# Turn schedule for the front PSUM banks, the hot-table split, and the order of grams and MLP layers, rewritten around shared step lists

A Trainium2 kernel in raw Bass, reviewed for correctness before it was run.

## The reference

~~~python
import numpy as np
import jax
import jax.numpy as jnp
def _softmax(x, axis=-1):
    return jax.nn.softmax(x, axis=axis)
def _gelu(x):
    return jax.nn.gelu(x, approximate=True)
def _silu(x):
    return jax.nn.silu(x)
def _sigmoid(x):
    return jax.nn.sigmoid(x)
def _layernorm(x, axis=-1, eps=1e-05):
    m = jnp.mean(x, axis=axis, keepdims=True)
    v = jnp.var(x, axis=axis, keepdims=True)
    return (x - m) / jnp.sqrt(v + eps)
def _scatter_add(tgt, idx, src, axis=0):
    return tgt.at[idx].add(src)
def _segment_sum(src, seg, n):
    return jax.ops.segment_sum(src, seg, n)
kernel_name = 'mk_dlrm_tower_d1_rec_r8_2a03e6'
def setup_inputs(seed: int=0):
    np.random.seed(seed)
    _w = jnp.asarray
    def _rec_inputs():
        import jax
        import jax.numpy as jnp
        _tk = jax.random.key(seed)
        ids = jnp.stack([jax.random.randint(jax.random.fold_in(_tk, 200 + f), (2048,), 0, v, jnp.int32) for f, v in enumerate([1000, 1000, 125000, 1000, 12500, 1250, 1000, 12500, 1000, 1000, 1250, 1250, 1000, 1000, 1250, 1000, 1250, 1000, 1000, 1250, 1250, 12500, 1250, 1000, 12500, 1000])], axis=1)
        tbl_0 = 0.05 * jax.random.normal(jax.random.fold_in(_tk, 500 + 0), (1000, 128), jnp.float32)
        tbl_1 = 0.05 * jax.random.normal(jax.random.fold_in(_tk, 500 + 1), (1000, 128), jnp.float32)
        tbl_2 = 0.05 * jax.random.normal(jax.random.fold_in(_tk, 500 + 2), (125000, 128), jnp.float32)
        tbl_3 = 0.05 * jax.random.normal(jax.random.fold_in(_tk, 500 + 3), (1000, 128), jnp.float32)
        tbl_4 = 0.05 * jax.random.normal(jax.random.fold_in(_tk, 500 + 4), (12500, 128), jnp.float32)
        tbl_5 = 0.05 * jax.random.normal(jax.random.fold_in(_tk, 500 + 5), (1250, 128), jnp.float32)
        tbl_6 = 0.05 * jax.random.normal(jax.random.fold_in(_tk, 500 + 6), (1000, 128), jnp.float32)
        tbl_7 = 0.05 * jax.random.normal(jax.random.fold_in(_tk, 500 + 7), (12500, 128), jnp.float32)
        tbl_8 = 0.05 * jax.random.normal(jax.random.fold_in(_tk, 500 + 8), (1000, 128), jnp.float32)
        tbl_9 = 0.05 * jax.random.normal(jax.random.fold_in(_tk, 500 + 9), (1000, 128), jnp.float32)
        tbl_10 = 0.05 * jax.random.normal(jax.random.fold_in(_tk, 500 + 10), (1250, 128), jnp.float32)
        tbl_11 = 0.05 * jax.random.normal(jax.random.fold_in(_tk, 500 + 11), (1250, 128), jnp.float32)
        tbl_12 = 0.05 * jax.random.normal(jax.random.fold_in(_tk, 500 + 12), (1000, 128), jnp.float32)
        tbl_13 = 0.05 * jax.random.normal(jax.random.fold_in(_tk, 500 + 13), (1000, 128), jnp.float32)
        tbl_14 = 0.05 * jax.random.normal(jax.random.fold_in(_tk, 500 + 14), (1250, 128), jnp.float32)
        tbl_15 = 0.05 * jax.random.normal(jax.random.fold_in(_tk, 500 + 15), (1000, 128), jnp.float32)
        tbl_16 = 0.05 * jax.random.normal(jax.random.fold_in(_tk, 500 + 16), (1250, 128), jnp.float32)
        tbl_17 = 0.05 * jax.random.normal(jax.random.fold_in(_tk, 500 + 17), (1000, 128), jnp.float32)
        tbl_18 = 0.05 * jax.random.normal(jax.random.fold_in(_tk, 500 + 18), (1000, 128), jnp.float32)
        tbl_19 = 0.05 * jax.random.normal(jax.random.fold_in(_tk, 500 + 19), (1250, 128), jnp.float32)
        tbl_20 = 0.05 * jax.random.normal(jax.random.fold_in(_tk, 500 + 20), (1250, 128), jnp.float32)
        tbl_21 = 0.05 * jax.random.normal(jax.random.fold_in(_tk, 500 + 21), (12500, 128), jnp.float32)
        tbl_22 = 0.05 * jax.random.normal(jax.random.fold_in(_tk, 500 + 22), (1250, 128), jnp.float32)
        tbl_23 = 0.05 * jax.random.normal(jax.random.fold_in(_tk, 500 + 23), (1000, 128), jnp.float32)
        tbl_24 = 0.05 * jax.random.normal(jax.random.fold_in(_tk, 500 + 24), (12500, 128), jnp.float32)
        tbl_25 = 0.05 * jax.random.normal(jax.random.fold_in(_tk, 500 + 25), (1000, 128), jnp.float32)
        _rk = jax.random.fold_in(_tk, 7)
        r_dense_features = 7.22013e-05 + 1.00017 * jax.random.normal(jax.random.fold_in(_rk, 101), (2048, 128), jnp.float32)
        W_top1 = 0.0456912 * jax.random.normal(jax.random.fold_in(_tk, 801), (479, 512), jnp.float32)
        W_top2 = 0.0441942 * jax.random.normal(jax.random.fold_in(_tk, 802), (512, 256), jnp.float32)
        W_top3 = 0.0625 * jax.random.normal(jax.random.fold_in(_tk, 803), (256, 1), jnp.float32)
        b_top1 = jnp.zeros((512,), jnp.float32)
        b_top2 = jnp.zeros((256,), jnp.float32)
        return (r_dense_features, ids, tbl_0, tbl_1, tbl_2, tbl_3, tbl_4, tbl_5, tbl_6, tbl_7, tbl_8, tbl_9, tbl_10, tbl_11, tbl_12, tbl_13, tbl_14, tbl_15, tbl_16, tbl_17, tbl_18, tbl_19, tbl_20, tbl_21, tbl_22, tbl_23, tbl_24, tbl_25, W_top1, b_top1, W_top2, b_top2, W_top3)
    r_dense_features, ids, tbl_0, tbl_1, tbl_2, tbl_3, tbl_4, tbl_5, tbl_6, tbl_7, tbl_8, tbl_9, tbl_10, tbl_11, tbl_12, tbl_13, tbl_14, tbl_15, tbl_16, tbl_17, tbl_18, tbl_19, tbl_20, tbl_21, tbl_22, tbl_23, tbl_24, tbl_25, W_top1, b_top1, W_top2, b_top2, W_top3 = _rec_inputs()
    def _L0_rec_setup():
        import jax, jax.numpy as jnp
        import numpy as np
        FEATURE_NUM = 27
        key = jax.random.key(seed)
        k1, k2 = jax.random.split(key)
        B, N, D = (8192, FEATURE_NUM - 1, 128)
        dense_features = jax.random.normal(k1, (B, D), dtype=jnp.float32)
        sparse_features = jax.random.normal(k2, (B, N, D), dtype=jnp.float32)
        return {'dense_features': dense_features, 'sparse_features': sparse_features}
    _L0_rec_all = _L0_rec_setup()
    _L0_rec_in = {k: v for k, v in _L0_rec_all.items() if k in ()}
    del _L0_rec_all
    return {'r_dense_features': r_dense_features, 'ids': ids, 'tbl_0': tbl_0, 'tbl_1': tbl_1, 'tbl_2': tbl_2, 'tbl_3': tbl_3, 'tbl_4': tbl_4, 'tbl_5': tbl_5, 'tbl_6': tbl_6, 'tbl_7': tbl_7, 'tbl_8': tbl_8, 'tbl_9': tbl_9, 'tbl_10': tbl_10, 'tbl_11': tbl_11, 'tbl_12': tbl_12, 'tbl_13': tbl_13, 'tbl_14': tbl_14, 'tbl_15': tbl_15, 'tbl_16': tbl_16, 'tbl_17': tbl_17, 'tbl_18': tbl_18, 'tbl_19': tbl_19, 'tbl_20': tbl_20, 'tbl_21': tbl_21, 'tbl_22': tbl_22, 'tbl_23': tbl_23, 'tbl_24': tbl_24, 'tbl_25': tbl_25, 'W_top1': W_top1, 'b_top1': b_top1, 'W_top2': W_top2, 'b_top2': b_top2, 'W_top3': W_top3}
def reference(r_dense_features, ids, tbl_0, tbl_1, tbl_2, tbl_3, tbl_4, tbl_5, tbl_6, tbl_7, tbl_8, tbl_9, tbl_10, tbl_11, tbl_12, tbl_13, tbl_14, tbl_15, tbl_16, tbl_17, tbl_18, tbl_19, tbl_20, tbl_21, tbl_22, tbl_23, tbl_24, tbl_25, W_top1, b_top1, W_top2, b_top2, W_top3):
    import jax
    import jax.numpy as jnp
    def _L0_rec_ref(dense_features, sparse_features):
        import jax, jax.numpy as jnp
        import numpy as np
        FEATURE_NUM = 27
        combined = jnp.concatenate([dense_features[:, None, :], sparse_features], axis=1)
        interactions = jnp.einsum('bfd,bgd->bfg', combined, combined)
        iu, ju = jnp.triu_indices(FEATURE_NUM, k=1)
        return interactions[:, iu, ju]
    e = jnp.stack([tbl_0[ids[:, 0]], tbl_1[ids[:, 1]], tbl_2[ids[:, 2]], tbl_3[ids[:, 3]], tbl_4[ids[:, 4]], tbl_5[ids[:, 5]], tbl_6[ids[:, 6]], tbl_7[ids[:, 7]], tbl_8[ids[:, 8]], tbl_9[ids[:, 9]], tbl_10[ids[:, 10]], tbl_11[ids[:, 11]], tbl_12[ids[:, 12]], tbl_13[ids[:, 13]], tbl_14[ids[:, 14]], tbl_15[ids[:, 15]], tbl_16[ids[:, 16]], tbl_17[ids[:, 17]], tbl_18[ids[:, 18]], tbl_19[ids[:, 19]], tbl_20[ids[:, 20]], tbl_21[ids[:, 21]], tbl_22[ids[:, 22]], tbl_23[ids[:, 23]], tbl_24[ids[:, 24]], tbl_25[ids[:, 25]]], axis=1)
    z = _L0_rec_ref(r_dense_features, e)
    z = z.reshape(z.shape[0], -1)
    h = jnp.concatenate([z, r_dense_features], axis=1)
    h = jnp.maximum(h @ W_top1 + b_top1, 0.0)
    h = jnp.maximum(h @ W_top2 + b_top2, 0.0)
    y = h @ W_top3
    return y
_drawn_inputs = setup_inputs
def setup_inputs(seed=0):
    import zlib
    import numpy as np
    out = dict(_drawn_inputs(seed))
    spreads = {'b_top1': (0.0, 0.1), 'b_top2': (0.0, 0.1)}
    factors = {}
    for name, (base, spread) in spreads.items():
        noise = np.random.default_rng([zlib.crc32(name.encode()), seed]).standard_normal(out[name].shape)
        drawn = base * np.exp(spread * noise) if base else spread * noise
        out[name] = jnp.asarray(drawn.astype(out[name].dtype))
    for name, factor in factors.items():
        out[name] = (out[name] * factor).astype(out[name].dtype)
    return out
~~~

## The kernel before

This version passed the check below.

~~~python
import concourse.bass as bass
from concourse import mybir
from contextlib import ExitStack
NUM_HOT = 8
def dlrm_tower(nc, ids, dense, tables, ident, hot_ids, hot_tables, hot_rows, pick, w1, b1, w2, b2, w3, out):
    fp32 = mybir.dt.float32
    fp32r = mybir.dt.float32r
    fp16 = mybir.dt.float16
    i32 = mybir.dt.int32
    ALU = mybir.AluOpType
    ACT = mybir.ActivationFunctionType
    P = 128
    TURNS = ids.shape[0] // 2
    NC = len(tables)
    NH = len(hot_tables)
    NR = NC + 1
    NF = NR + NH
    D = dense.shape[2]
    NJ = NF - 1
    HALF_K = 16
    SB = 2 * P
    HP_ROWS, HC = hot_rows.shape
    SLOTS = 4
    N1, N2 = w1.shape[1], w2.shape[1]
    C1, C2 = N1 // P, N2 // P
    PIECES, FILL = pair_pieces(NF)
    ZC = len(FILL)
    GROUPS = (NR + 3) // 4
    FRONT = NH // 2 + GROUPS
    GATHERED = 16 * NC
    MOVED = 16 * len(PIECES)
    RELUS = C1 + C2
    assert NH % SLOTS == 0 and C1 == 4 and C2 == 2 and NR + NH == 27
    ctx = ExitStack()
    with ctx:
        def sb(name, shape, dt=fp32):
            return ctx.enter_context(nc.sbuf_tensor(name, shape, dt))
        def sem(name):
            return ctx.enter_context(nc.semaphore(name))
        idx = [sb(f"idx{t}", [P, NC], i32) for t in range(2)]
        rows = [sb(f"rows{t}", [P, NR, D]) for t in range(2)]
        feats = sb("feats", [D, 2, P, NF])
        denseT = sb("denseT", [D, 4, 2, 32])
        gram = sb("gram", [P, NJ * SB])
        pairs = sb("pairs", [P, ZC, SB])
        h1 = sb("h1", [P, C1, SB])
        h2 = sb("h2", [P, C2, SB])
        y = sb("y", [1, TURNS * SB])
        ident_sb = sb("ident_sb", [P, P])
        w1_sb = sb("w1_sb", [P, ZC + 1, N1])
        w2_sb = sb("w2_sb", [P, C1, N2])
        w3_sb = sb("w3_sb", [P, C2])
        b1_sb = sb("b1_sb", [P, C1])
        b2_sb = sb("b2_sb", [P, C2])
        hot_hi = sb("hot_hi", [P, NH, HC, D], fp32r)
        hot_lo = sb("hot_lo", [P, NH, HC, D], fp32r)
        onehot = [sb(f"onehot{n}", [P, HC, SB], fp32r) for n in range(SLOTS)]
        hot_rows_sb = sb("hot_rows_sb", [P, HC])
        hot_ids_sb = sb("hot_ids_sb", [NH, TURNS * SB], fp16)
        pick_sb = sb("pick_sb", [NH, NH, P], fp16)
        raw = [gram[0:HP_ROWS, n * HC * D:(n + 1) * HC * D] for n in range(SLOTS)]
        raw_ids = gram[0:NH, SLOTS * HC * D:SLOTS * HC * D + TURNS * SB].bitcast(i32)
        psum = ctx.enter_context(nc.psum_tensor("psum", [P, 8, 512], fp32))
        FP, GP, HP, IP = (0, 1), (2, 3), (4, 5), (6, 7)
        idx_in = [sem(f"idx_in{t}") for t in range(2)]
        dense_in = [sem(f"dense_in{t}") for t in range(2)]
        gathered = [sem(f"gathered{t}") for t in range(2)]
        raw_in = [sem(f"raw_in{n}") for n in range(SLOTS)]
        ids_in = sem("ids_in")
        consts_in = sem("consts_in")
        weights_in = sem("weights_in")
        hot_split = sem("hot_split")
        ids_cast = sem("ids_cast")
        spread = sem("spread")
        compared = sem("compared")
        front = [sem(f"front{b}") for b in range(2)]
        front_out = [sem(f"front_out{b}") for b in range(2)]
        gram_done = [sem(f"gram_done{h}") for h in range(2)]
        gram_out = [sem(f"gram_out{h}") for h in range(2)]
        pairs_in = sem("pairs_in")
        mlp_a = sem("mlp_a")
        mlp_b = sem("mlp_b")
        relu_out = sem("relu_out")
        dense_out = sem("dense_out")
        y_out = sem("y_out")
        stored = sem("stored")
        tile_begun = sem("tile_begun")
        block = ctx.enter_context(nc.Block())
        def front_use(t, g):
            n = NH + GROUPS * t + g
            return n % 2, n // 2 + 1
        def wait_transposed(eng, s, t):
            b, n = front_use(t, GROUPS - 1)
            eng.wait_ge(front[b], FRONT * s + n)
        def copy_rows(eng, copy, bank, s):
            for t in range(2):
                for g in range(GROUPS):
                    w = min(4, NR - 4 * g)
                    b, n = front_use(t, g)
                    if b != bank:
                        continue
                    eng.wait_ge(front[b], FRONT * s + n)
                    copy(feats[:, t, :, 4 * g:4 * g + w],
                         psum[:, FP[b], 0:w * P].rearrange("d (f n) -> d n f", f=w)).then_inc(front_out[b], 1)
        def copy_gram(eng, copy, h, s, t, first):
            dst = gram[0:NJ, :].rearrange("i (j s t h k) -> i j s t h k", j=NJ, s=4, t=2, h=2)
            if t == 0 and not first:
                eng.wait_ge(pairs_in, MOVED * s)
            eng.wait_ge(gram_done[h], 2 * s + t + 1)
            for q in range(4):
                copy(dst[:, :, q, t, h, :],
                     psum[32 * q:32 * q + NJ, GP[h], 0:HALF_K * NJ].rearrange(
                         "i (k j) -> i j k", j=NJ)).then_inc(gram_out[h], 1)
        @block.sync
        def _(sp):
            def load_tiles(s):
                for t in range(2):
                    sp.wait_ge(gathered[t], GATHERED * s)
                    sp.dma_start(idx[t][:, :], ids[2 * s + t, :, :]).then_inc(idx_in[t], 16)
                for t in range(2):
                    wait_transposed(sp, s - 1, t)
                    sp.dma_start(rows[t][:, 0, :], dense[2 * s + t, :, :]).then_inc(dense_in[t], 16)
            def move_pairs(s):
                for h in range(2):
                    sp.wait_ge(gram_out[h], 8 * (s + 1))
                for c, p0, n, j0, w in PIECES:
                    sp.dma_start(pairs[p0:p0 + n * w, c, :],
                                 gram[0:n, (j0 - 1) * SB:(j0 - 1 + w) * SB].rearrange(
                                     "i (j b) -> i j b", j=w)).then_inc(pairs_in, 16)
            for t in range(2):
                sp.dma_start(idx[t][:, :], ids[t, :, :]).then_inc(idx_in[t], 16)
            sp.dma_start(raw_ids, hot_ids).then_inc(ids_in, 16)
            sp.dma_start(pick_sb[:, :, :], pick).then_inc(consts_in, 16)
            sp.dma_start(hot_rows_sb[0:HP_ROWS, :], hot_rows).then_inc(consts_in, 16)
            sp.dma_start(ident_sb[:, :], ident).then_inc(consts_in, 16)
            for f in range(NH):
                if f >= SLOTS:
                    sp.wait_ge(hot_split, 2 * (f - SLOTS + 1))
                sp.dma_start(raw[f % SLOTS], hot_tables[f].rearrange("(p c) d -> p (c d)", c=HC)
                             ).then_inc(raw_in[f % SLOTS], 16)
                if f == SLOTS - 1:
                    for t in range(2):
                        sp.dma_start(rows[t][:, 0, :], dense[t, :, :]).then_inc(dense_in[t], 16)
                    sp.dma_start(w1_sb[:, :, :], w1.rearrange("(c p) n -> p c n", p=P)).then_inc(weights_in, 16)
                    sp.dma_start(w2_sb[:, :, :], w2.rearrange("(c p) n -> p c n", p=P)).then_inc(weights_in, 16)
                    sp.dma_start(w3_sb[:, :], w3).then_inc(weights_in, 16)
                    sp.dma_start(b1_sb[:, :], b1).then_inc(weights_in, 16)
                    sp.dma_start(b2_sb[:, :], b2).then_inc(weights_in, 16)
            with sp.Fori(1, TURNS) as s:
                load_tiles(s)
                move_pairs(s - 1)
            move_pairs(TURNS - 1)
            sp.wait_ge(y_out, TURNS)
            sp.dma_start(out, y[:, :]).then_inc(stored, 16)
            sp.wait_ge(stored, 16)
        @block.gpsimd
        def _(pool):
            def turn(s, first):
                for t in range(2):
                    pool.wait_ge(idx_in[t], 16 * (s + 1))
                    if not first:
                        wait_transposed(pool, s - 1, t)
                    pool.sem_inc(tile_begun, 1)
                    for f in range(NC):
                        pool.indirect_dma_start(
                            out=rows[t][:, f + 1, :], out_offset=None, in_=tables[f],
                            in_offset=bass.IndirectOffsetOnAxis(ap=idx[t][:, f:f + 1], axis=0),
                        ).then_inc(gathered[t], 16)
            turn(0, True)
            with pool.Fori(1, TURNS) as s:
                turn(s, False)
        @block.vector
        def _(dve):
            def compare(s, f, first):
                dve.wait_ge(spread, NH * s + f - f % 2 + 2)
                if f >= SLOTS:
                    dve.wait_ge(front[f % 2], FRONT * s + (f - SLOTS) // 2 + 1)
                elif not first:
                    dve.wait_ge(front[f % 2], FRONT * (s - 1) + (f + NH - SLOTS) // 2 + 1)
                ids_b = psum[0:HP_ROWS, IP[f // 2 % 2], (f % 2) * SB:(f % 2 + 1) * SB]
                nc.vector.tensor_tensor(
                    onehot[f % SLOTS][0:HP_ROWS, :, :],
                    ids_b.rearrange("p (o b) -> p o b", o=1).to_broadcast([HP_ROWS, HC, SB]),
                    hot_rows_sb[0:HP_ROWS, :].rearrange("p (c o) -> p c o", o=1).to_broadcast(
                        [HP_ROWS, HC, SB]),
                    ALU.is_equal).then_inc(compared, 1)
            def copy(o, x):
                return nc.vector.tensor_copy(o, x)
            def turn(s, first, last):
                for f in range(SLOTS, NH):
                    compare(s, f, first)
                copy_rows(dve, copy, 1, s)
                copy_gram(dve, copy, 1, s, 0, first)
                if not last:
                    for f in range(0, SLOTS // 2):
                        compare(s + 1, f, False)
                copy_gram(dve, copy, 1, s, 1, first)
                if not last:
                    for f in range(SLOTS // 2, SLOTS):
                        compare(s + 1, f, False)
            def split(f):
                dve.wait_ge(raw_in[f % SLOTS], 16 * (f // SLOTS + 1))
                hi, lo = (x[0:HP_ROWS, f, :, :].rearrange("p c d -> p (c d)") for x in (hot_hi, hot_lo))
                nc.vector.tensor_copy(hi, raw[f % SLOTS]).then_inc(hot_split, 1)
                dve.wait_ge(hot_split, 2 * f + 1)
                nc.vector.tensor_tensor(lo, raw[f % SLOTS], hi.bitcast(fp32), ALU.subtract).then_inc(hot_split, 1)
            dve.wait_ge(ids_in, 16)
            nc.vector.tensor_copy(hot_ids_sb[:, :], raw_ids).then_inc(ids_cast, 1)
            dve.wait_ge(consts_in, 16 * 3)
            for f in range(NH):
                split(f)
                if f >= SLOTS:
                    compare(0, f - SLOTS, True)
            turn(0, True, False)
            with dve.Fori(1, TURNS - 1) as s:
                turn(s, False, False)
            turn(TURNS - 1, False, True)
        @block.scalar
        def _(act):
            def copy(o, x):
                return nc.scalar.activation(o, x, ACT.Copy)
            def copy_hot(s, f):
                act.wait_ge(front[f % 2], FRONT * s + f // 2 + 1)
                copy(feats[:, :, :, NR + f].rearrange("d t n -> d (t n)"),
                     psum[:, FP[f % 2], 0:SB]).then_inc(front_out[f % 2], 1)
            def copy_dense(s):
                for t in range(2):
                    b, n = front_use(t, 0)
                    act.wait_ge(front_out[b], FRONT * s + n)
                copy(denseT[:, :, :, :], feats[:, :, :, 0].rearrange("d t (s k) -> d s t k", s=4)
                     ).then_inc(dense_out, 1)
            def relu(dst, bias, bank, chunks):
                for n, c in enumerate(chunks):
                    nc.scalar.activation(dst[:, c, :], psum[:, bank, n * SB:(n + 1) * SB], ACT.Relu,
                                         bias=bias[:, c:c + 1]).then_inc(relu_out, 1)
            def layer1a(s):
                act.wait_ge(mlp_a, 2 * s + 1)
                relu(h1, b1_sb, HP[0], (0, 1))
            def layer1b(s):
                act.wait_ge(mlp_b, 2 * s + 1)
                relu(h1, b1_sb, HP[1], (2, 3))
            def layer2(s):
                act.wait_ge(mlp_a, 2 * s + 2)
                relu(h2, b2_sb, HP[0], (0, 1))
            def layer3(s):
                act.wait_ge(mlp_b, 2 * s + 2)
                copy(y[:, bass.ds(s * SB, SB)], psum[0:1, HP[1], 0:SB]).then_inc(y_out, 1)
            def turn(s, first):
                for f in range(NH):
                    copy_hot(s, f)
                copy_rows(act, copy, 0, s)
                copy_gram(act, copy, 0, s, 0, first)
                if not first:
                    layer1a(s - 1)
                    layer1b(s - 1)
                copy_dense(s)
                copy_gram(act, copy, 0, s, 1, first)
                if not first:
                    layer2(s - 1)
                    layer3(s - 1)
            act.wait_ge(weights_in, 16 * 5)
            turn(0, True)
            with act.Fori(1, TURNS) as s:
                turn(s, False)
            for layer in (layer1a, layer1b, layer2, layer3):
                layer(TURNS - 1)
        @block.tensor
        def _(pe):
            def spread_ids(s, f):
                nc.tensor.matmul(psum[0:HP_ROWS, IP[f // 2 % 2], (f % 2) * SB:(f % 2 + 1) * SB],
                                 pick_sb[:, f, 0:HP_ROWS], hot_ids_sb[:, bass.ds(s * SB, SB)],
                                 start=True, stop=True).then_inc(spread, 1)
            def hot(s, f, first, last_turn):
                pe.wait_ge(compared, NH * s + f + 1)
                if first:
                    pe.wait_ge(hot_split, 2 * f + 2)
                b, n = f % 2, f // 2
                if not (first and n == 0):
                    pe.wait_ge(front_out[b], FRONT * s + n)
                for part in (hot_hi, hot_lo):
                    for c in range(HC):
                        last = nc.tensor.matmul(psum[:, FP[b], 0:SB], part[0:HP_ROWS, f, c, :],
                                                onehot[f % SLOTS][0:HP_ROWS, c, :],
                                                start=(part is hot_hi and c == 0),
                                                stop=(part is hot_lo and c == HC - 1))
                last.then_inc(front[b], 1)
                if f % 2 == 1:
                    for n in (f + 3, f + 4):
                        if n < NH:
                            spread_ids(s, n)
                        elif not last_turn:
                            spread_ids(s + 1, n - NH)
            def transposes(s, t):
                pe.wait_ge(dense_in[t], 16 * (s + 1))
                pe.wait_ge(gathered[t], GATHERED * (s + 1))
                for g in range(GROUPS):
                    b, n = front_use(t, g)
                    pe.wait_ge(front_out[b], FRONT * s + n - 1)
                    for f in range(4 * g, min(4 * g + 4, NR)):
                        last = nc.tensor.transpose(psum[:, FP[b], (f - 4 * g) * P:(f - 4 * g + 1) * P],
                                                   rows[t][:, f, :], ident_sb[:, :])
                    last.then_inc(front[b], 1)
            def grams(s, t, h, first):
                if h == 0:
                    for g in (GROUPS - 2, GROUPS - 1):
                        b, n = front_use(t, g)
                        pe.wait_ge(front_out[b], FRONT * s + n)
                if not (first and t == 0):
                    pe.wait_ge(gram_out[h], 4 * (2 * s + t))
                for k in range(HALF_K):
                    for q in range(4):
                        n = 32 * q + HALF_K * h + k
                        last = nc.tensor.matmul(psum[32 * q:32 * q + NJ, GP[h], k * NJ:(k + 1) * NJ],
                                                feats[:, t, n, 0:NJ], feats[:, t, n, 1:NF],
                                                start=True, stop=True)
                last.then_inc(gram_done[h], 1)
            def layer1(half, done):
                for c in (2 * half, 2 * half + 1):
                    o = psum[:, HP[half], (c % 2) * SB:(c % 2 + 1) * SB]
                    nc.tensor.matmul(o, w1_sb[:, ZC, c * P:(c + 1) * P],
                                     denseT[:, :, :, :].rearrange("d s t k -> d (s t k)"),
                                     start=True, stop=False)
                    for z in range(ZC):
                        last = nc.tensor.matmul(o, w1_sb[0:FILL[z], z, c * P:(c + 1) * P],
                                                pairs[0:FILL[z], z, :], start=False, stop=(z == ZC - 1))
                last.then_inc(done, 1)
            def layer1a(s):
                pe.wait_ge(pairs_in, MOVED * (s + 1))
                pe.wait_ge(dense_out, s + 1)
                if not (isinstance(s, int) and s == 0):
                    pe.wait_ge(relu_out, RELUS * s)
                layer1(0, mlp_a)
            def layer1b(s):
                if not (isinstance(s, int) and s == 0):
                    pe.wait_ge(y_out, s)
                layer1(1, mlp_b)
            def layer2(s):
                pe.wait_ge(relu_out, RELUS * s + C1)
                for m in range(C2):
                    for c in range(C1):
                        last = nc.tensor.matmul(psum[:, HP[0], m * SB:(m + 1) * SB],
                                                w2_sb[:, c, m * P:(m + 1) * P], h1[:, c, :],
                                                start=(c == 0), stop=(c == C1 - 1))
                last.then_inc(mlp_a, 1)
            def layer3(s):
                pe.wait_ge(relu_out, RELUS * (s + 1))
                for m in range(C2):
                    last = nc.tensor.matmul(psum[0:1, HP[1], 0:SB], w3_sb[:, m:m + 1], h2[:, m, :],
                                            start=(m == 0), stop=(m == C2 - 1))
                last.then_inc(mlp_b, 1)
            def turn(s, first, last_turn):
                for f in range(NH):
                    hot(s, f, first, last_turn)
                for t in range(2):
                    transposes(s, t)
                layers = (layer1a, layer1b, layer2, layer3)
                for n in range(4):
                    grams(s, n // 2, n % 2, first)
                    if not first:
                        layers[n](s - 1)
            pe.wait_ge(consts_in, 16 * 3)
            pe.wait_ge(ids_cast, 1)
            for f in range(4):
                spread_ids(0, f)
            turn(0, True, False)
            pe.wait_ge(weights_in, 16 * 5)
            with pe.Fori(1, TURNS - 1) as s:
                turn(s, False, False)
            turn(TURNS - 1, False, True)
            for layer in (layer1a, layer1b, layer2, layer3):
                layer(TURNS - 1)
def pair_pieces(nf):
    sizes, top = [], nf - 1
    while top > 0:
        w = min(3, top)
        sizes.append((top, top - w + 1, w))
        top -= w
    fill, pieces = [], []
    for n, j0, w in sizes:
        c = next((c for c, x in enumerate(fill) if x + n * w <= 128), None)
        if c is None:
            c = len(fill)
            fill.append(0)
        pieces.append((c, fill[c], n, j0, w))
        fill[c] += n * w
    return pieces, fill
def kernel(**inputs):
    import numpy as np
    import concourse.bacc as bacc
    from concourse.bass_utils import run_bass_kernel_spmd
    ids = np.asarray(inputs["ids"])
    dense = np.asarray(inputs["r_dense_features"])
    w1 = np.asarray(inputs["W_top1"])
    tables = [np.asarray(inputs[f"tbl_{f}"]) for f in range(ids.shape[1])]
    batch, d = dense.shape
    nf = len(tables) + 1
    hot = [f for f, x in enumerate(tables) if x.shape[0] == 1000][:NUM_HOT]
    cold = [f for f in range(len(tables)) if f not in hot]
    order = [0] + [f + 1 for f in cold + hot]
    def by_tile(a):
        return a.reshape(batch // 256, 4, 2, 32, -1).transpose(0, 2, 1, 3, 4).reshape(batch // 128, 128, -1)
    pieces, fill = pair_pieces(nf)
    rows = np.full((len(fill) + 1, 128), -1)
    row_of = {(i, j): n for n, (i, j) in enumerate(zip(*np.triu_indices(nf, 1)))}
    for c, p0, n, j0, w in pieces:
        for i in range(n):
            for j in range(j0, j0 + w):
                if i < j:
                    rows[c, p0 + w * i + j - j0] = row_of[tuple(sorted((order[i], order[j])))]
    rows[-1, :d] = len(row_of) + np.arange(d)
    padded = np.concatenate([w1, np.zeros((1, w1.shape[1]), w1.dtype)])
    by_tiles = by_tile(ids)
    arrays = {
        "ids": by_tiles[:, :, cold],
        "dense": by_tile(dense),
        "ident": np.eye(128, dtype=np.float32),
        "hot_ids": by_tiles[:, :, hot].transpose(2, 0, 1).reshape(len(hot), batch),
        "hot_rows": np.arange(1000, dtype=np.float32).reshape(125, 8),
        "pick": np.repeat(np.eye(len(hot), dtype=np.float16)[:, :, None], 128, axis=2),
        "w1": padded[rows.ravel()],
        "b1": np.asarray(inputs["b_top1"]).reshape(-1, 128).T,
        "w2": np.asarray(inputs["W_top2"]),
        "b2": np.asarray(inputs["b_top2"]).reshape(-1, 128).T,
        "w3": np.asarray(inputs["W_top3"]).reshape(-1, 128).T,
    }
    for f, x in enumerate(tables):
        arrays[f"table{f}"] = x
    arrays = {k: np.ascontiguousarray(v) for k, v in arrays.items()}
    nc = bacc.Bacc("TRN2", target_bir_lowering=False, num_devices=1)
    ap = {k: nc.dram_tensor(k, v.shape, mybir.dt.from_np(v.dtype), kind="ExternalInput").ap()
          for k, v in arrays.items()}
    out = nc.dram_tensor("out", (1, batch), mybir.dt.float32, kind="ExternalOutput").ap()
    dlrm_tower(nc, ap["ids"], ap["dense"], [ap[f"table{f}"] for f in cold], ap["ident"], ap["hot_ids"],
               [ap[f"table{f}"] for f in hot], ap["hot_rows"], ap["pick"],
               ap["w1"], ap["b1"], ap["w2"], ap["b2"], ap["w3"], out)
    r = run_bass_kernel_spmd(nc, [arrays], core_ids=[0])
    return r.results[0]["out"].reshape(batch, 1)
~~~

## The change

The kernel computes pairwise feature interactions and a three-layer MLP for a recommendation tower, with eight small tables looked up by one-hot matmul and the rest gathered. The change puts each turn's order into step lists (`FRONTS`, `TILE1`, `STEPS`, `LAST_STEPS`) that the tensor and scalar engines both walk. Transposes of tile 0 now sit between hot lookups, and tile-1 work sits between grams and MLP layers. All front-bank evacuation moves to the scalar engine, which also rounds the hot tables to fp32r. The vector engine is left with the one cast of the hot ids, residuals, compares and half the gram copies.

~~~diff
--- before.py
+++ after.py
@@ -25,13 +25,21 @@
     C1, C2 = N1 // P, N2 // P
     PIECES, FILL = pair_pieces(NF)
     ZC = len(FILL)
     GROUPS = (NR + 3) // 4
-    FRONT = NH // 2 + GROUPS
     GATHERED = 16 * NC
     MOVED = 16 * len(PIECES)
     RELUS = C1 + C2
-    assert NH % SLOTS == 0 and C1 == 4 and C2 == 2 and NR + NH == 27
+    assert NH == 8 and SLOTS == 4 and GROUPS == 5 and C1 == 4 and C2 == 2 and NR + NH == 27
+    FRONTS = [("hot", 0), ("hot", 1), ("hot", 2), ("hot", 3), ("rows", 0, 0), ("hot", 4), ("rows", 0, 1),
+              ("hot", 5), ("rows", 0, 2), ("hot", 6), ("rows", 0, 3), ("hot", 7), ("rows", 0, 4)]
+    TILE1 = [("rows", 1, g) for g in range(GROUPS)]
+    FRONT = (len(FRONTS) + GROUPS) // 2
+    STEPS = (FRONTS + TILE1[:2] + [("gram", 0, 0)] + TILE1[2:4] + [("layer", "1a")] + TILE1[4:]
+             + [("gram", 0, 1), ("layer", "1b"), ("dense",), ("gram", 1, 0), ("layer", "2"),
+                ("gram", 1, 1), ("layer", "3")])
+    LAST_STEPS = (FRONTS + [("gram", 0, 0), ("layer", "1a"), ("gram", 0, 1), ("layer", "1b"),
+                            ("layer", "2"), ("layer", "3")] + TILE1 + [("gram", 1, 0), ("gram", 1, 1), ("dense",)])
     ctx = ExitStack()
     with ctx:
         def sb(name, shape, dt=fp32):
             return ctx.enter_context(nc.sbuf_tensor(name, shape, dt))
@@ -68,8 +76,9 @@
         raw_in = [sem(f"raw_in{n}") for n in range(SLOTS)]
         ids_in = sem("ids_in")
         consts_in = sem("consts_in")
         weights_in = sem("weights_in")
+        hot_rounded = sem("hot_rounded")
         hot_split = sem("hot_split")
         ids_cast = sem("ids_cast")
         spread = sem("spread")
         compared = sem("compared")
@@ -85,24 +94,16 @@
         y_out = sem("y_out")
         stored = sem("stored")
         tile_begun = sem("tile_begun")
         block = ctx.enter_context(nc.Block())
-        def front_use(t, g):
-            n = NH + GROUPS * t + g
+        def front_use(*use):
+            n = (FRONTS + TILE1).index(use)
             return n % 2, n // 2 + 1
+        def wait_front(eng, sems, s, *use):
+            b, n = front_use(*use)
+            eng.wait_ge(sems[b], FRONT * s + n)
         def wait_transposed(eng, s, t):
-            b, n = front_use(t, GROUPS - 1)
-            eng.wait_ge(front[b], FRONT * s + n)
-        def copy_rows(eng, copy, bank, s):
-            for t in range(2):
-                for g in range(GROUPS):
-                    w = min(4, NR - 4 * g)
-                    b, n = front_use(t, g)
-                    if b != bank:
-                        continue
-                    eng.wait_ge(front[b], FRONT * s + n)
-                    copy(feats[:, t, :, 4 * g:4 * g + w],
-                         psum[:, FP[b], 0:w * P].rearrange("d (f n) -> d n f", f=w)).then_inc(front_out[b], 1)
+            wait_front(eng, front, s, "rows", t, GROUPS - 1)
         def copy_gram(eng, copy, h, s, t, first):
             dst = gram[0:NJ, :].rearrange("i (j s t h k) -> i j s t h k", j=NJ, s=4, t=2, h=2)
             if t == 0 and not first:
                 eng.wait_ge(pairs_in, MOVED * s)
@@ -134,9 +135,9 @@
             sp.dma_start(hot_rows_sb[0:HP_ROWS, :], hot_rows).then_inc(consts_in, 16)
             sp.dma_start(ident_sb[:, :], ident).then_inc(consts_in, 16)
             for f in range(NH):
                 if f >= SLOTS:
-                    sp.wait_ge(hot_split, 2 * (f - SLOTS + 1))
+                    sp.wait_ge(hot_split, f - SLOTS + 1)
                 sp.dma_start(raw[f % SLOTS], hot_tables[f].rearrange("(p c) d -> p (c d)", c=HC)
                              ).then_inc(raw_in[f % SLOTS], 16)
                 if f == SLOTS - 1:
                     for t in range(2):
@@ -173,11 +174,11 @@
         def _(dve):
             def compare(s, f, first):
                 dve.wait_ge(spread, NH * s + f - f % 2 + 2)
                 if f >= SLOTS:
-                    dve.wait_ge(front[f % 2], FRONT * s + (f - SLOTS) // 2 + 1)
+                    wait_front(dve, front, s, "hot", f - SLOTS)
                 elif not first:
-                    dve.wait_ge(front[f % 2], FRONT * (s - 1) + (f + NH - SLOTS) // 2 + 1)
+                    wait_front(dve, front, s - 1, "hot", f + NH - SLOTS)
                 ids_b = psum[0:HP_ROWS, IP[f // 2 % 2], (f % 2) * SB:(f % 2 + 1) * SB]
                 nc.vector.tensor_tensor(
                     onehot[f % SLOTS][0:HP_ROWS, :, :],
                     ids_b.rearrange("p (o b) -> p o b", o=1).to_broadcast([HP_ROWS, HC, SB]),
@@ -185,49 +186,54 @@
                         [HP_ROWS, HC, SB]),
                     ALU.is_equal).then_inc(compared, 1)
             def copy(o, x):
                 return nc.vector.tensor_copy(o, x)
+            def rest(f):
+                dve.wait_ge(hot_rounded, f + 1)
+                nc.vector.tensor_tensor(hot_lo[0:HP_ROWS, f, :, :].rearrange("p c d -> p (c d)"), raw[f % SLOTS],
+                                        hot_hi[0:HP_ROWS, f, :, :].rearrange("p c d -> p (c d)").bitcast(fp32),
+                                        ALU.subtract).then_inc(hot_split, 1)
             def turn(s, first, last):
                 for f in range(SLOTS, NH):
+                    if first:
+                        rest(f)
                     compare(s, f, first)
-                copy_rows(dve, copy, 1, s)
-                copy_gram(dve, copy, 1, s, 0, first)
-                if not last:
-                    for f in range(0, SLOTS // 2):
-                        compare(s + 1, f, False)
-                copy_gram(dve, copy, 1, s, 1, first)
-                if not last:
-                    for f in range(SLOTS // 2, SLOTS):
-                        compare(s + 1, f, False)
-            def split(f):
-                dve.wait_ge(raw_in[f % SLOTS], 16 * (f // SLOTS + 1))
-                hi, lo = (x[0:HP_ROWS, f, :, :].rearrange("p c d -> p (c d)") for x in (hot_hi, hot_lo))
-                nc.vector.tensor_copy(hi, raw[f % SLOTS]).then_inc(hot_split, 1)
-                dve.wait_ge(hot_split, 2 * f + 1)
-                nc.vector.tensor_tensor(lo, raw[f % SLOTS], hi.bitcast(fp32), ALU.subtract).then_inc(hot_split, 1)
+                for t in range(2):
+                    if not last:
+                        for f in (2 * t, 2 * t + 1):
+                            compare(s + 1, f, False)
+                    copy_gram(dve, copy, 1, s, t, first)
             dve.wait_ge(ids_in, 16)
             nc.vector.tensor_copy(hot_ids_sb[:, :], raw_ids).then_inc(ids_cast, 1)
             dve.wait_ge(consts_in, 16 * 3)
-            for f in range(NH):
-                split(f)
-                if f >= SLOTS:
-                    compare(0, f - SLOTS, True)
+            for f in range(SLOTS):
+                rest(f)
+                compare(0, f, True)
             turn(0, True, False)
             with dve.Fori(1, TURNS - 1) as s:
                 turn(s, False, False)
             turn(TURNS - 1, False, True)
         @block.scalar
         def _(act):
             def copy(o, x):
                 return nc.scalar.activation(o, x, ACT.Copy)
+            def round_hot(f):
+                act.wait_ge(raw_in[f % SLOTS], 16 * (f // SLOTS + 1))
+                copy(hot_hi[0:HP_ROWS, f, :, :].rearrange("p c d -> p (c d)"), raw[f % SLOTS]).then_inc(hot_rounded, 1)
             def copy_hot(s, f):
-                act.wait_ge(front[f % 2], FRONT * s + f // 2 + 1)
+                b, n = front_use("hot", f)
+                act.wait_ge(front[b], FRONT * s + n)
                 copy(feats[:, :, :, NR + f].rearrange("d t n -> d (t n)"),
-                     psum[:, FP[f % 2], 0:SB]).then_inc(front_out[f % 2], 1)
+                     psum[:, FP[b], 0:SB]).then_inc(front_out[b], 1)
+            def copy_rows(s, t, g):
+                w = min(4, NR - 4 * g)
+                b, n = front_use("rows", t, g)
+                act.wait_ge(front[b], FRONT * s + n)
+                copy(feats[:, t, :, 4 * g:4 * g + w],
+                     psum[:, FP[b], 0:w * P].rearrange("d (f n) -> d n f", f=w)).then_inc(front_out[b], 1)
             def copy_dense(s):
                 for t in range(2):
-                    b, n = front_use(t, 0)
-                    act.wait_ge(front_out[b], FRONT * s + n)
+                    wait_front(act, front_out, s, "rows", t, 0)
                 copy(denseT[:, :, :, :], feats[:, :, :, 0].rearrange("d t (s k) -> d s t k", s=4)
                      ).then_inc(dense_out, 1)
             def relu(dst, bias, bank, chunks):
                 for n, c in enumerate(chunks):
@@ -244,26 +250,31 @@
                 relu(h2, b2_sb, HP[0], (0, 1))
             def layer3(s):
                 act.wait_ge(mlp_b, 2 * s + 2)
                 copy(y[:, bass.ds(s * SB, SB)], psum[0:1, HP[1], 0:SB]).then_inc(y_out, 1)
-            def turn(s, first):
-                for f in range(NH):
-                    copy_hot(s, f)
-                copy_rows(act, copy, 0, s)
-                copy_gram(act, copy, 0, s, 0, first)
-                if not first:
-                    layer1a(s - 1)
-                    layer1b(s - 1)
-                copy_dense(s)
-                copy_gram(act, copy, 0, s, 1, first)
-                if not first:
-                    layer2(s - 1)
-                    layer3(s - 1)
+            layers = {"1a": layer1a, "1b": layer1b, "2": layer2, "3": layer3}
+            def turn(s, steps, first):
+                for kind, *n in steps:
+                    if kind == "hot":
+                        if first and n[0] >= SLOTS - 1 and n[0] < NH - 1:
+                            round_hot(n[0] + 1)
+                        copy_hot(s, *n)
+                    elif kind == "rows":
+                        copy_rows(s, *n)
+                    elif kind == "gram" and n[1] == 0:
+                        copy_gram(act, copy, 0, s, n[0], first)
+                    elif kind == "dense":
+                        copy_dense(s)
+                    elif kind == "layer" and not first:
+                        layers[n[0]](s - 1)
+            for f in range(SLOTS):
+                round_hot(f)
             act.wait_ge(weights_in, 16 * 5)
-            turn(0, True)
-            with act.Fori(1, TURNS) as s:
-                turn(s, False)
-            for layer in (layer1a, layer1b, layer2, layer3):
+            turn(0, STEPS, True)
+            with act.Fori(1, TURNS - 1) as s:
+                turn(s, STEPS, False)
+            turn(TURNS - 1, LAST_STEPS, False)
+            for layer in layers.values():
                 layer(TURNS - 1)
         @block.tensor
         def _(pe):
             def spread_ids(s, f):
@@ -272,12 +283,12 @@
                                  start=True, stop=True).then_inc(spread, 1)
             def hot(s, f, first, last_turn):
                 pe.wait_ge(compared, NH * s + f + 1)
                 if first:
-                    pe.wait_ge(hot_split, 2 * f + 2)
-                b, n = f % 2, f // 2
-                if not (first and n == 0):
-                    pe.wait_ge(front_out[b], FRONT * s + n)
+                    pe.wait_ge(hot_split, f + 1)
+                b, n = front_use("hot", f)
+                if not (first and n == 1):
+                    pe.wait_ge(front_out[b], FRONT * s + n - 1)
                 for part in (hot_hi, hot_lo):
                     for c in range(HC):
                         last = nc.tensor.matmul(psum[:, FP[b], 0:SB], part[0:HP_ROWS, f, c, :],
                                                 onehot[f % SLOTS][0:HP_ROWS, c, :],
@@ -289,23 +300,22 @@
                         if n < NH:
                             spread_ids(s, n)
                         elif not last_turn:
                             spread_ids(s + 1, n - NH)
-            def transposes(s, t):
-                pe.wait_ge(dense_in[t], 16 * (s + 1))
-                pe.wait_ge(gathered[t], GATHERED * (s + 1))
-                for g in range(GROUPS):
-                    b, n = front_use(t, g)
-                    pe.wait_ge(front_out[b], FRONT * s + n - 1)
-                    for f in range(4 * g, min(4 * g + 4, NR)):
-                        last = nc.tensor.transpose(psum[:, FP[b], (f - 4 * g) * P:(f - 4 * g + 1) * P],
-                                                   rows[t][:, f, :], ident_sb[:, :])
-                    last.then_inc(front[b], 1)
+            def transposes(s, t, g):
+                if g == 0:
+                    pe.wait_ge(dense_in[t], 16 * (s + 1))
+                    pe.wait_ge(gathered[t], GATHERED * (s + 1))
+                b, n = front_use("rows", t, g)
+                pe.wait_ge(front_out[b], FRONT * s + n - 1)
+                for f in range(4 * g, min(4 * g + 4, NR)):
+                    last = nc.tensor.transpose(psum[:, FP[b], (f - 4 * g) * P:(f - 4 * g + 1) * P],
+                                               rows[t][:, f, :], ident_sb[:, :])
+                last.then_inc(front[b], 1)
             def grams(s, t, h, first):
                 if h == 0:
-                    for g in (GROUPS - 2, GROUPS - 1):
-                        b, n = front_use(t, g)
-                        pe.wait_ge(front_out[b], FRONT * s + n)
+                    wait_front(pe, front_out, s, "rows", t, GROUPS - 1)
+                    wait_front(pe, front_out, s, *(("hot", NH - 1) if t == 0 else ("rows", 1, GROUPS - 2)))
                 if not (first and t == 0):
                     pe.wait_ge(gram_out[h], 4 * (2 * s + t))
                 for k in range(HALF_K):
                     for q in range(4):
@@ -347,28 +357,29 @@
                 for m in range(C2):
                     last = nc.tensor.matmul(psum[0:1, HP[1], 0:SB], w3_sb[:, m:m + 1], h2[:, m, :],
                                             start=(m == 0), stop=(m == C2 - 1))
                 last.then_inc(mlp_b, 1)
-            def turn(s, first, last_turn):
-                for f in range(NH):
-                    hot(s, f, first, last_turn)
-                for t in range(2):
-                    transposes(s, t)
-                layers = (layer1a, layer1b, layer2, layer3)
-                for n in range(4):
-                    grams(s, n // 2, n % 2, first)
-                    if not first:
-                        layers[n](s - 1)
+            layers = {"1a": layer1a, "1b": layer1b, "2": layer2, "3": layer3}
+            def turn(s, steps, first, last_turn):
+                for kind, *n in steps:
+                    if kind == "hot":
+                        hot(s, *n, first, last_turn)
+                    elif kind == "rows":
+                        transposes(s, *n)
+                    elif kind == "gram":
+                        grams(s, *n, first)
+                    elif kind == "layer" and not first:
+                        layers[n[0]](s - 1)
             pe.wait_ge(consts_in, 16 * 3)
             pe.wait_ge(ids_cast, 1)
             for f in range(4):
                 spread_ids(0, f)
-            turn(0, True, False)
+            turn(0, STEPS, True, False)
             pe.wait_ge(weights_in, 16 * 5)
             with pe.Fori(1, TURNS - 1) as s:
-                turn(s, False, False)
-            turn(TURNS - 1, False, True)
-            for layer in (layer1a, layer1b, layer2, layer3):
+                turn(s, STEPS, False, False)
+            turn(TURNS - 1, LAST_STEPS, False, True)
+            for layer in layers.values():
                 layer(TURNS - 1)
 def pair_pieces(nf):
     sizes, top = [], nf - 1
     while top > 0:
~~~

## The check

The check is the build for the chip, then a run in the instruction-level simulator with its race detector on. The run must end, and the outputs must be finite and agree with the reference within bounds. The ways it can end:

A. it passes
B. a data race: two accesses to the same memory (SBUF, PSUM or DRAM) that nothing orders, a PSUM bank conflict among them
C. a semaphore race: a wait that different increments can meet, or an increment or clear that is not ordered with a wait and can change what the wait sees
D. deadlock or hang: instructions wait on each other for ever, whether the build finds the cycle, the simulator stops, or the run times out
E. NaN or inf turns up in an output or on the way
F. wrong values: finite, but they differ from the reference by more than the check allows
G. a read of memory that was never written or still holds another tile's data, or an access out of bounds
H. the build refuses the kernel: no space, an operand or instruction that the hardware rules do not allow, or a check of the builder such as low-precision accumulation
I. the chip stops the program with an error

## The review, before the run

Sizes: 8 turns, `NR`=19, `NH`=8, `GROUPS`=5. `FRONTS` has 13 uses and `TILE1` has 5, so `FRONT` is 9 per bank.

**Front banks 0 and 1.** Alternating the 18 uses gives these sequences:
- Bank 0: hot0, hot2, rows00 to rows04, rows11, rows13. That is nine.
- Bank 1: hot1, hot3 to hot7, rows10, rows12, rows14. That is nine.

PE is the only incrementer of `front`. ACT is now the only incrementer of `front_out`. Both engines meet the uses in `FRONTS + TILE1` order in both step lists. PE waits for `FRONT * s + n - 1` before use n, and ACT waits for `FRONT * s + n`. Only `n == 1` of turn 0 skips the wait. No read shares a bank with a write.

**feats.** `gram00` waits for rows04 (bank 0, 7) and hot7 (bank 1, 6). `gram10` waits for rows14 (bank 1, 9) and rows13 (bank 0, 9). ACT copies in order, so every column is present. Tile-1 copies that overlap `gram00` write `feats[:, 1]`, while the gram reads `feats[:, 0]`. The next turn's hot copies write both tiles, but they wait on PE work issued after `gram11`. The Trainium skill's TensorE page says matmuls complete in program order.

**denseT.** `copy_dense` waits for its own rows00 and rows10 copies (9s+3 and 9s+7). It follows ACT's `layer1b(s - 1)`, which waited on `mlp_b`, so the previous `denseT` readers are finished. In `LAST_STEPS` it comes even later, and PE's final `layer1a` still waits for `dense_out` 8.

**Hot split and raw (doubtful place, start-up cycle).** ACT rounds tables 0 to 3 first. It then rounds table f+1 before copying hot f, for f = 3 to 6.
- `round_hot(4)` needs the load of table 4, which needs `hot_split` 1, which is `rest(0)`. That is already possible.
- `rest(5)` needs `round_hot(5)`, which sits after ACT's rows00 copy and so needs PE past hot3. Compares and rests 0 to 3 suffice.
- `rest(6)` needs the rows01 copy, then PE hot4, then `rest(4)`.
- `rest(7)` needs the rows02 copy, then hot5, then `rest(5)`.

Every chain descends, so there is no cycle. The weights that ACT waits for are issued by SP at `f == SLOTS - 1`, before any SP wait.

A raw slot is refilled after `hot_split >= f - SLOTS + 1`. That implies both the DVE read and, through `hot_rounded`, the ACT read. Gram copies overwrite the raw area only after `gram_done`. PE raises that after hot7, which waited for `hot_split` 8. `raw_ids` was consumed before `ids_cast`.

**onehot and ID banks 6 and 7.** Slot f waits for hot f-4, or for hot f+4 of the previous turn. The helper gives the right counts (hot4 to hot7 are bank 1, 3 to 6). The `spread` refills still follow the compares that hot1, 3, 5 and 7 waited for.

**DVE order.** `compare(s+1, 0..1)` needs only hot5's spreads and hot4/hot5 completions. `compare(s+1, 2..3)` comes after the tile-0 gram copy, which needs nothing from turn s+1.

**gram and pairs.** Each h gets 8 increments of `gram_out` per turn, matching `8 * (s + 1)`. `move_pairs(s)` needs `gram10` copied, and PE runs that after `layer1b(s - 1)` in both lists. Gram overwrites wait for `MOVED * s`.

**MLP banks 4 and 5.** The waits on `relu_out`, `y_out`, `mlp_a` and `mlp_b` are unchanged, and the layers keep the order 1a, 1b, 2, 3. In the last turn ACT runs the four back to back, in the same order as PE, so each wait has a producer ahead of it.

**rows and idx.** `wait_transposed` resolves to rows04 (bank 0, 7) and rows14 (bank 1, 9), the last transposes of each tile.

**Trips.** ACT now runs 0, 1 to 6, 7, like PE and DVE. SP and Pool cover 1 to 7 in their loops.

**Numerics.** `hot_hi` is now written by an ACT Copy into an fp32r tile instead of a DVE copy. The residual is taken from the stored value. The Trainium skill's ScalarE page gives fp32 internal compute, so Copy adds nothing beyond the output rounding.

The least trusted place is the start-up interleave of `round_hot`, `rest` and the raw slots, with the ACT fp32r write next.

A 88%, B 4%, C 1%, D 3%, E 0.5%, F 1.5%, G 0.5%, H 1%, I 0.5%.

Forecast: A.

## The result

The version passed the check.

## Which parts matter

Each of these was run through the same check:

- the change without its part at lines 293 to 370 (from `def transposes(s, t):`) of the kernel before: was refused by the build ("ValueError: (0, 0) is not in list /   line 376, in _: turn(0, True, False) /   line 366, in turn: transposes(s, t)")

## Why

**Shared order on the front banks.** `front_use` looks each use up in `FRONTS + TILE1`, 18 entries that alternate banks, so `FRONT` is 9. Tensor and scalar engines walk the same `STEPS` or `LAST_STEPS`, so their uses of a bank occur in the same order. The tensor engine waits with `pe.wait_ge(front_out[b], FRONT * s + n - 1)`, and the scalar engine waits for `FRONT * s + n`. If the `- 1` in `hot` were lost, hot 0 and hot 1 of turn 0 would still skip the wait, but hot 2 would wait for the copy of its own result while that copy waits for hot 2 (not run).

**The last turn.** `turn(TURNS - 1, LAST_STEPS, False)` on the scalar engine matches the tensor engine's last call. Suppose the scalar loop had kept `act.Fori(1, TURNS)` over `STEPS`.
- Scalar order: the first four tile-1 row copies come before its relu of `layer1a`. In turn 7 it would stand at the copy of rows (1, 0), waiting for `front[1]` to reach 9·7 + 7 = 70.
- Tensor order under `LAST_STEPS`: `layer2` comes before `TILE1`. It would stand there waiting for `relu_out` to reach 6·6 + 4 = 40.

Each holds what the other needs, so the kernel would hang (not run).

**The start-up chain.** The scalar engine runs `round_hot(n[0] + 1)` before copying hot `n[0]`, for n from 3 to 6. So table 4 is rounded before copy 3, and the later tables follow in the same way. No rounding waits on a lookup of its own table or of a later one. Rounding table n after copying hot n would close a cycle:
- in scalar order, copy 4 stands ahead of rounding 4 and waits for hot 4;
- hot 4 waits for `hot_split` 5, that is `rest(4)`;
- `rest(4)` waits for `hot_rounded` 5, which lies behind copy 4 (not run).

**One increment per table.** `hot_split` used to count two per table and now counts one, reaching 8. The two waiters that remain were changed: `sp.wait_ge(hot_split, f - SLOTS + 1)` and `pe.wait_ge(hot_split, f + 1)`. The vector engine's own wait on it gave way to `dve.wait_ge(hot_rounded, f + 1)`. With the old SP formula, the load of table 7 would wait for 8. The eighth increment is `rest(7)`, which needs that load (not run).

**feats and denseT.** The tile-0 gram waits for rows (0, 4) and hot 7. The tile-1 gram waits for rows (1, 4) and rows (1, 3). That closes one last use on each bank. Tile-1 copies that overlap the first gram write `feats[:, 1]`, while the gram reads `feats[:, 0]`. `copy_dense` comes after the scalar engine's `layer1b`, which waited on `mlp_b`, so the earlier readers of `denseT` are done.

**The raw area.** It aliases `gram`. Its last reader is `rest(7)`; hot 7 waits for `hot_split` 8, and every gram follows hot 7.

**The run with a part left out.** With lines 293 to 370 of the earlier kernel kept, the build stopped: "ValueError: (0, 0) is not in list". The old `transposes` calls `front_use(t, g)`, while the new list holds tuples such as `("rows", 0, 0)`. This shows that the step list and the tensor engine's code must change together, and that this stale key, which is not in the list, is caught at build. It says nothing about any wait on the machine.

**Not settled.** No run weakened a single wait, so which waits are strictly needed is unknown. The wait for hot 7 may be redundant in execution, since the scalar engine copies in order and rows (0, 4) comes after hot 7. Whether the race detector would accept its removal was not run. The pass shows the values were within bounds. It does not show how much accuracy the scalar engine's rounding into `fp32r` gains or costs against the earlier vector copy.

## On a chip

The pass leaves open how a chip's scalar engine rounds a Copy into `fp32r`; nothing shown settles that. It also leaves open engine timings other than the simulator's: the Trainium skill's PSUM page says that two engines on one bank and quadrant at once raise an error and corrupt data, and against that stand the semaphore waits in the code and the detector's clean run.

## The review in hindsight

The forecast was right. The deciding step was listing the nine uses of each bank and checking that both engines "meet the uses in `FRONTS + TILE1` order in both step lists". Following `rest(5)`, `rest(6)` and `rest(7)` down to work already possible closed the likeliest hang.

One step was brief and one rested on an assumption. "`move_pairs(s)` needs `gram10` copied" names a part of the wait: `sp.wait_ge(gram_out[h], 8 * (s + 1))` covers both halves, so the copies of both tile-1 grams are needed. The part named is enough for the conclusion, because `gram10` follows `layer1b(s - 1)` in each list.

The numerics paragraph rests on "fp32 internal compute". That does not describe rounding to `fp32r`, so the claim that Copy adds nothing was an assumption that the pass is consistent with but does not isolate.

## What to carry to other kernels

When two engines hand a bank back and forth by counts, list every use in order, and check that both engines walk that order in each variant of the turn, the last one included. When a semaphore's increments per item change, recount every waiter on it, also on the queues that issue DMAs. Looking uses up by name in one shared list turns a call whose key is not in the list into a build error, as the run with the old `transposes` showed; a wrong key that is in the list is not caught this way.
